# A change to a kernel

A Trainium2 kernel in raw Bass. Each change is traced through the code before it is run; then its result is given, and at the end why.

## The inputs

The reference program's inputs, by name, type and shape:

~~~text
x: float32 [1, 128, 256, 256]
L0_conv_nonbatched_bias: float32 [1, 8, 256, 256]
L0_conv_Wq: float32 [256, 256]
L0_conv_Wk: float32 [256, 256]
L0_conv_Wv: float32 [256, 256]
L0_conv_Wg: float32 [256, 256]
L0_conv_gating_bias: float32 [256]
L0_conv_Wo: float32 [256, 256]
L0_conv_bo: float32 [256]
L1_conv_mask: float32 [1, 128, 256]
L1_conv_nonbatched_bias: float32 [1, 8, 256, 256]
L1_conv_w_qkv: float32 [768, 256]
L1_conv_w_gate: float32 [256, 256]
L1_conv_gating_bias: float32 [256]
L1_conv_w_o: float32 [256, 256]
L1_conv_b_o: float32 [256]
~~~

## The kernel

This version passes the check below. Parts that the changes do not touch are left out, as marked.

~~~python
import itertools
import concourse.bass as bass
import concourse.mybir as mybir
from contextlib import ExitStack
ROWS, TOK, CH, HEADS, HC = 128, 256, 256, 8, 32
P = 128
CT = CH // P
TT = TOK // P
HG = HEADS // 4
GROUP = 8
W_SCALE = 256.0
GATED_SCALE = 16.0
V_SCALE = GATED_SCALE / 2
SCALING = HC ** -0.5
COARSE = 2.0 ** 15
FINE = 8.0
MASK_ROW = 96
MAX_K = (96, 98)
EXP_K = 100
GN_EPS = 1e-5
# ... lines 21 to 26 stand in the diff
def place(h):
    return h % 4 * HG + h // 4
class Row:
    def __init__(self, layer, turns, off, unroll=UNROLL):
        self.layer, self.turns, self.off, self.unroll = layer, turns, off, unroll
    def plus(self, n):
        return Row(self.layer, self.turns, self.off + n, self.unroll)
    def active(self):
        return not isinstance(self.turns, int) or 0 <= self.off < ROWS
    def last(self):
        return isinstance(self.turns, int) and self.off == ROWS - 1
    def index(self):
        return self.turns * self.unroll + self.off
    def ring(self, n):
        return self.off % n
    def ring_slice(self, n):
        if isinstance(self.turns, int):
            return bass.ds(self.off % n, 1)
        return bass.ds((self.turns * self.unroll + (self.off + n)) % n, 1)
    def count(self, per_row, c):
        return self.turns * (self.unroll * per_row) + ((self.off + self.layer * ROWS) * per_row + c)
    def lap(self, n, per_lap, c):
        return self.turns * (self.unroll // n * per_lap) + ((self.off + self.layer * ROWS) // n * per_lap + c)
def slots(engine, layer, body, unroll=UNROLL):
    for s in range(-2, FIRST_LOOP):
        body(Row(layer, 0, s))
    with engine.Fori(FIRST_LOOP // unroll, LAST_LOOP // unroll) as turns:
        for u in range(unroll):
            body(Row(layer, turns, u, unroll))
    for s in range(LAST_LOOP, ROWS + 6):
        body(Row(layer, 0, s))
def wait(engine, sem, value, passed=None):
    if isinstance(value, int) and value <= 0:
        return
    engine.wait_ge(sem, value)
    if passed is not None and not isinstance(value, int):
        engine.sem_inc(passed, 1)
def build(nc, a, out):
    f32, f16 = mybir.dt.float32, mybir.dt.float16
    AXIS = mybir.AxisListType
    ALU, ACT = mybir.AluOpType, mybir.ActivationFunctionType
    x1 = nc.dram_tensor("layer0_out", (CH, ROWS * TOK), f32, kind="Internal").ap()
    mask_dram = nc.dram_tensor("mask_pieces", (ROWS, 2, TOK), f16, kind="Internal").ap()
    src = [a["xT"], x1]
    dst = [x1, out]
    ctx = ExitStack()
    with ctx:
        def sb(name, shape, dt):
            return ctx.enter_context(nc.sbuf_tensor(name, shape, dt))
        def sem(name):
            return ctx.enter_context(nc.semaphore(name))
        bias_q = sb("bias_q", [P, HEADS, TT, TOK], f32)
        bias_k = sb("bias_k", [P, HEADS, TT, TOK], f32)
        w_hi = [[sb(f"w_hi{l}{m}", [P, CT, CH], f16) for m in "qkvg"] for l in range(2)]
        w_lo = [[sb(f"w_lo{l}{m}", [P, CT, CH], f16) for m in "qkvg"] for l in range(2)]
        w_out_hi = [sb(f"w_out_hi{l}", [P, CT, CH], f16) for l in range(2)]
        w_out_lo = [sb(f"w_out_lo{l}", [P, CT, CH], f16) for l in range(2)]
        out_bias = sb("out_bias", [P, 2, CT], f32)
        gate_bias = sb("gate_bias", [P, 2, CT], f32)
        half_gate_bias = sb("half_gate_bias", [P, 2, CT], f32)
        group_avg = sb("group_avg", [P, P], f32)
        ident = sb("ident", [P, P], f32)
        ones = sb("ones", [P, HC], f32)
# ... lines 90 to 98 stand in the diff
        layer_sum = sb("layer_sum", [P, CT], f32)
# ... lines 100 to 105 stand in the diff
        rstd = sb("rstd", [P, CT], f32)
        shift_x = sb("shift_x", [P, CT], f32)
        x_in = sb("x_in", [P, 2, CT, TOK], f32)
        x_norm = sb("x_norm", [P, 2, CT, TOK], f32)
        x_hi = sb("x_hi", [P, 2, CT, TOK], f16)
        x_lo = sb("x_lo", [P, 2, CT, TOK], f16)
        qk_f32 = [sb(f"{m}_f32", [P, 2, HG, TOK], f32) for m in "qk"]
        qk_hi = [sb(f"{m}_hi", [P, 2, HG, TOK], f16) for m in "qk"]
        qk_lo = [sb(f"{m}_lo", [P, 2, HG, TOK], f16) for m in "qk"]
        stack = [sb(f"{m}_stack", [P, 4, HEADS, TOK], f16) for m in "qk"]
        v_sb = sb("v_sb", [P, 4, TT, CH], f32)
        gate_tanh = sb("gate_tanh", [P, 4, HG, TOK], f32)
# ... lines 118 to 126 left out
        gated = sb("gated", [P, 2, HG, TOK], f32)
        gated_hi = sb("gated_hi", [P, 2, HG, TOK], f16)
        gated_lo = sb("gated_lo", [P, 2, HG, TOK], f16)
        attn = sb("attn", [P, 2, CT, TOK], f32)
# ... lines 131 to 134 left out
        x_stat = [t.rearrange("p h t k -> p (h t k)").rearrange("p (i c t) -> p i c t", i=2, c=CT)[:, i]
                  for t in (probs[:, 1], bias_k[:, :, :, :]) for i in range(2)]
        def bank(name):
            return ctx.enter_context(nc.psum_tensor(name, [P, 2, TOK], f32))
        max_bank = [bank(f"max_bank{i}") for i in range(2)]
        exp_bank = [bank(f"exp_bank{i}") for i in range(2)]
        pa, pb = bank("proj_a"), bank("proj_b")
        av_bank, den_bank = bank("av_bank"), bank("den_bank")
        shift_ps = pb[0:HEADS * TT, 0, 0:P]
        sp_passed, pool_passed, act_passed, dve_passed = (sem(f"{e}_passed") for e in ("sp", "pool", "act", "dve"))
        const_in, w_in, mask_in = sem("const_in"), sem("w_in"), sem("mask_in")
        bias_q_in, bias_k_in = sem("bias_q_in"), sem("bias_k_in")
# ... lines 147 to 152 stand in the diff
        mask_step = sem("mask_step")
        norm_v, norm_c, norm_avg, norm_std = sem("norm_v"), sem("norm_c"), sem("norm_avg"), sem("norm_std")
        x_loaded = [sem(f"x_loaded{i}") for i in range(2)]
        x_norm_ready, x_hi_ready, x_lo_ready = sem("x_norm_ready"), sem("x_hi_ready"), sem("x_lo_ready")
        q_psum, k_psum, g_psum, v_psum = sem("q_psum"), sem("k_psum"), sem("g_psum"), sem("v_psum")
        qk_psum = [q_psum, k_psum]
        qk_hi_ready = [sem("q_hi_ready"), sem("k_hi_ready")]
        qk_f32_ready = [sem("q_f32_ready"), sem("k_f32_ready")]
        qk_lo_ready = [sem("q_lo_ready"), sem("k_lo_ready")]
        stack_in = [sem(f"stack_in{i}") for i in range(4)]
        STACK_INC = [6 * 16, 8 * 16]
        v_ready, gate_ready = sem("v_ready"), sem("gate_ready")
        max_psum, max_done = sem("max_psum"), sem("max_done")
        coarse_ready, fine_ready = sem("coarse_ready"), sem("fine_ready")
        shift_psum = sem("shift_psum")
        shift_in = [sem(f"shift_in{i}") for i in range(4)]
        SHIFT_INC = [2 * 16, 3 * 16]
        exp_psum, logits_ready = sem("exp_psum"), sem("logits_ready")
        probs_ready, sum_ready = sem("probs_ready"), sem("sum_ready")
        av_psum, den_psum = sem("av_psum"), sem("den_psum")
        avg_ready, den_left = sem("avg_ready"), sem("den_left")
        recip_part_ready, recip_ready = sem("recip_part_ready"), sem("recip_ready")
        gated_ready, out_psum = sem("gated_ready"), sem("out_psum")
        gated_hi_ready, gated_lo_ready = sem("gated_hi_ready"), sem("gated_lo_ready")
        res_in = [sem(f"res_in{i}") for i in range(2)]
        out_left = sem("out_left")
        y_ready, stats_ready, centre_ready = sem("y_ready"), sem("stats_ready"), sem("centre_ready")
        y_out = [sem(f"y_out{i}") for i in range(2)]
        def ring4_full(r, incs):
            inc = incs[r.layer]
            if not r.active():
                return 0
            return r.turns * inc + (r.off // 4 * inc + r.layer * (ROWS // 4) * incs[0] + inc)
        def stack_full(r):
            return ring4_full(r, STACK_INC)
        def shift_full(r):
            return ring4_full(r, SHIFT_INC)
        def channel_major(x, first, n):
            return x.rearrange("(c p) t -> p c t", p=P)[:, :, bass.ds(first, n)]
# ... lines 192 to 200 stand in the diff
                sp.dma_start(x_stat[i], channel_major(a["xT"], i * STAT_TOK, STAT_TOK)).then_inc(stat_in[i], 16)
            for l in range(2):
                for m in range(4):
                    sp.dma_start(w_stage[:, l, m], a["w_proj"][l, m].rearrange("(c p) e -> p c e", p=P)
                                 ).then_inc(w_in, 16)
                sp.dma_start(w_out_stage[:, l], a["w_out"][l].rearrange("(c p) e -> p c e", p=P)).then_inc(w_out_in, 16)
            sp.dma_start(mask_row[:, :], a["mask"]).then_inc(mask_in, 16)
            sp.dma_start(mask_bias[:, :, :], a["mask_k"]).then_inc(mask_in, 16)
            sp.dma_start(group_avg[:, :], a["group_avg"]).then_inc(const_in, 16)
            sp.dma_start(ident[:, :], a["ident"]).then_inc(const_in, 16)
            for i, n in enumerate(("L0_conv_gating_bias", "L1_conv_gating_bias")):
# ... lines 212 to 226 stand in the diff
            sp.wait_ge(mask_out, 16)
            sp.wait_ge(stack_init, 64)
            def load_bias_q(l):
                if l:
                    sp.wait_ge(max_done, 8 * ROWS)
                sp.dma_start(bias_q[:, :, :, :], a["bias_q"][l]).then_inc(bias_q_in, 16)
            def load_bias_k(l):
# ... lines 234 to 240 stand in the diff
                if s.active():
                    i = s.ring(4)
                    wait(sp, exp_psum, s.plus(-4).count(8, 8), sp_passed)
                    if l == 1:
                        sp.dma_start(stack[0][MASK_ROW:MASK_ROW + 2, i], a["q_rows"]).then_inc(stack_in[i], 16)
                        sp.dma_start(stack[1][MASK_ROW:MASK_ROW + 2, i],
                                     mask_dram[bass.ds(s.index(), 1)].rearrange("o r t -> (o r) t")
                                     .unsqueeze(1).broadcast_to([2, HEADS, TOK])).then_inc(stack_in[i], 16)
                r = s.plus(-2)
                if r.active():
                    i, b = r.ring(4), r.ring(2)
                    wait(sp, coarse_ready, r.count(1, 1), sp_passed)
# ... lines 253 to 255 left out
                    wait(sp, fine_ready, r.count(1, 1), sp_passed)
                    sp.dma_start(stack[0][MASK_ROW + 3:MASK_ROW + 4, i], fine[:, b]).then_inc(shift_in[i], 16)
                if s.active():
                    i, b = s.ring(4), s.ring(2)
                    for m, part, ready, where in ((0, qk_hi, qk_hi_ready, (0, 1)), (1, qk_hi, qk_hi_ready, (0, 2)),
                                                  (0, qk_lo, qk_lo_ready, (2,)), (1, qk_lo, qk_lo_ready, (1,))):
                        wait(sp, ready[m], s.count(1, 1), sp_passed)
                        for w in where:
                            sp.dma_start(stack[m][HC * w:HC * (w + 1), i], part[m][:, b]).then_inc(stack_in[i], 16)
                if isinstance(s.turns, int):
                    if l == 0 and s.off == -1:
                        load_bias_q(0)
                        load_bias_k(0)
                    if l == 0 and s.off == ROWS:
                        sp.wait_ge(x_norm_ready, ROWS)
                        for i in range(2):
                            sp.wait_ge(y_out[i], 16 * (ROWS // 2 - 4))
                            sp.dma_start(x_in[:, i], channel_major(x1, i * TOK, TOK)).then_inc(x_loaded[i], 16)
                    if l == 0 and s.off == ROWS + 1:
                        load_bias_q(1)
                    if l == 0 and s.off == ROWS + 2:
# ... lines 277 to 279 left out
            for i in range(2):
                sp.wait_ge(y_out[i], 16 * ROWS)
        @block.gpsimd
        def _(pool):
            scaled = itertools.count(1)
            def low_weights(stage, hi, lo):
                pool.tensor_scalar(stage, stage, W_SCALE, 1.0, ALU.mult, ALU.mult).then_inc(w_scaled, 1)
                pool.wait_ge(w_scaled, next(scaled))
                pool.tensor_tensor(lo[:, :, :], stage, hi[:, :, :], ALU.subtract).then_inc(w_lo_ready, 1)
# ... lines 289 to 293 left out
            for l in range(2):
                for m in range(4):
                    pool.wait_ge(w_hi_ready, 4 * l + m + 1)
                    low_weights(w_stage[:, l, m], w_hi[l][m], w_lo[l][m])
# ... lines 298 to 301 left out
            pool.tensor_scalar(half_gate_bias[:, :, :], gate_bias[:, :, :], 0.5, 1.0, ALU.mult, ALU.mult
                               ).then_inc(gate_bias_ready, 1)
            def slot(s):
                r = s.plus(-5)
                if r.active() and not r.last():
# ... lines 307 to 309 left out
                    pool.tensor_tensor(gated[:, b].rearrange("p g t -> p (g t)"), avg[:, :, :].rearrange("p g t -> p (g t)"),
                                       recip[:, :], ALU.mult).then_inc(gated_ready, 1)
                r = s.plus(-3)
                if r.active() and not r.last():
                    key_sum(r, 0)
                r = s.plus(-5)
                if r.active() and not r.last():
# ... lines 317 to 319 left out
                    pool.tensor_tensor(gated_lo[:, b], gated[:, b], gated_hi[:, b], ALU.subtract
# ... lines 321 to 325 left out
                if r.last():
# ... lines 327 to 330 left out
                if r.active():
# ... lines 332 to 336 left out
                    pool.tensor_tensor(x_lo[:, i], x_norm[:, i], x_hi[:, i], ALU.subtract).then_inc(x_lo_ready, 1)
                r = s.plus(-5)
                if r.active() and not r.last():
                    i = r.ring(2)
                    wait(pool, res_in[i], r.lap(2, 16, 16))
                    wait(pool, out_left, r.count(1, 1), pool_passed)
                    pool.tensor_tensor(y[:, i], y[:, i], attn[:, i], ALU.add).then_inc(y_ready, 1)
            def low_half(r, m):
                b = r.ring(2)
                wait(pool, qk_f32_ready[m], r.count(1, 1), pool_passed)
                wait(pool, qk_hi_ready[m], r.count(1, 1), pool_passed)
                q = r.plus(-2)
                wait(pool, stack_in[q.ring(4)], stack_full(q), pool_passed)
                pool.tensor_tensor(qk_lo[m][:, b], qk_f32[m][:, b], qk_hi[m][:, b], ALU.subtract
                                   ).then_inc(qk_lo_ready[m], 1)
            def key_sum(r, g):
                wait(pool, probs_ready, r.count(4, 2 * g + 2), pool_passed)
                wait(pool, den_psum, r.plus(-1).count(2, g + 1), pool_passed)
                pr = probs[:, r.ring(2), 4 * g:4 * (g + 1)]
                pool.tensor_tensor(probs_sum[:, g], pr[:, :, 0, :], pr[:, :, 1, :], ALU.add).then_inc(sum_ready, 1)
            for l in range(2):
# ... lines 358 to 363 stand in the diff
                    act.activation(w_hi[l][m][:, :, :], w_stage[:, l, m], ACT.Copy, scale=W_SCALE
                                   ).then_inc(w_hi_ready, 1)
            act.wait_ge(w_out_in, 32)
            for l in range(2):
                act.activation(w_out_hi[l][:, :, :], w_out_stage[:, l], ACT.Copy, scale=W_SCALE).then_inc(w_hi_ready, 1)
            def exponentials(r, g, tiles):
                l, i = r.layer, r.ring(2)
                if 0 in tiles:
                    wait(act, logits_ready, r.count(8, 4 * g + 4), act_passed)
                for t in tiles:
                    pr = probs[:, i, 4 * g:4 * (g + 1), t, :]
                    if l:
                        act.activation(pr, pr, ACT.Exp, bias=mask_bias[:, bass.ds(r.index(), 1), t]
# ... lines 377 to 393 left out
            def high_gated(r):
                if r.active():
# ... lines 396 to 398 left out
                    act.activation(gated_hi[:, b], gated[:, b], ACT.Copy).then_inc(gated_hi_ready, 1)
            def slot(s):
# ... lines 401 to 417 left out
                if r.active() and s.active():
                    i = r.ring(2)
                    wait(act, x_norm_ready, r.plus(-2).count(1, 1), act_passed)
                    act.dma_start(x_in[:, i], channel_major(src[l], r.index() * TOK, TOK)).then_inc(x_loaded[i], 16)
# ... lines 422 to 424 left out
                if r.active():
                    i = r.ring(2)
                    if r.off == 0 and isinstance(r.turns, int):
                        act.wait_ge(norm_v, 6 * (l + 1))
                        act.wait_ge(w_lo_ready, 10)
                    wait(act, x_lo_ready, r.plus(-2).count(1, 1))
                    act.wait_ge(x_loaded[i], r.lap(2, 16, 16))
                    for c in range(CT):
                        op = act.activation(x_norm[:, i, c], x_in[:, i, c], ACT.Identity,
                                            bias=shift_x[:, c:c + 1], scale=rstd[:, c:c + 1])
                    op.then_inc(x_norm_ready, 1)
                if s.active():
                    act.wait_ge(v_psum, s.count(1, 1))
                    wait(act, av_psum, s.plus(-4).count(2, 2))
                    act.activation(v_sb[:, s.ring(4)], pa[:, :, :], ACT.Copy, scale=V_SCALE / W_SCALE).then_inc(v_ready, 1)
                r = s.plus(-5)
                if r.active():
                    i = r.ring(2)
                    wait(act, y_out[i], r.plus(-2).lap(2, 16, 16), act_passed)
                    if l == 0:
                        wait(act, stats_ready, r.plus(-2).count(1, 1), act_passed)
                    act.dma_start(y[:, i], channel_major(src[l], r.index() * TOK, TOK)).then_inc(res_in[i], 16)
# ... lines 447 to 450 left out
                if r.active():
                    i = r.ring(2)
                    wait(act, y_ready, r.count(1, 1), act_passed)
                    act.dma_start(channel_major(dst[l], r.index() * TOK, TOK), y[:, i]).then_inc(y_out[i], 16)
# ... lines 455 to 458 left out
                if r.active() and l == 0:
                    i = r.ring(2)
                    if r.off == 0 and isinstance(r.turns, int):
                        act.wait_ge(centre_ready, 2)
                    wait(act, y_ready, r.count(1, 1))
                    for c in range(CT):
                        op = act.activation(attn[:, i, c], y[:, i, c], ACT.Square, bias=neg_centre[:, c:c + 1],
                                            accum_out=row_square[:, c, bass.ds(r.index(), 1)])
                    op.then_inc(stats_ready, 1)
                r = s.plus(1)
                if r.active():
                    i = r.ring(2)
                    act.wait_ge(x_norm_ready, r.count(1, 1))
# ... lines 472 to 477 stand in the diff
                    act.wait_ge(g_psum, s.count(1, 1))
                    wait(act, avg_ready, s.plus(-4).count(1, 1))
                    for g in range(HG):
                        op = act.activation(gate_tanh[:, s.ring(4), g], pb[:, g, :], ACT.Tanh,
                                            bias=half_gate_bias[:, l, g:g + 1], scale=0.5 / W_SCALE)
                    op.then_inc(gate_ready, 1)
                r = s.plus(-5)
                if r.active():
                    i = r.ring(2)
                    act.wait_ge(out_psum, r.count(1, 1))
                    wait(act, y_ready, r.plus(-2).count(1, 1))
                    if l == 0:
                        wait(act, stats_ready, r.plus(-2).count(1, 1))
                    else:
                        act.wait_ge(stats_ready, ROWS)
                    for c in range(CT):
                        kept = {"accum_out": row_sum[:, c, bass.ds(r.index(), 1)]} if l == 0 else {}
                        op = act.activation(attn[:, i, c], pa[:, c, :], ACT.Identity, bias=out_bias[:, l, c:c + 1],
                                            scale=1.0 / (W_SCALE * GATED_SCALE), **kept)
                    op.then_inc(out_left, 1)
                if l == 1 and isinstance(s.turns, int) and s.off == 1:
# ... lines 499 to 510 stand in the diff
                slots(act, l, slot)
# ... lines 512 to 527 stand in the diff
            op.then_inc(mask_step, 1)
            dve.wait_ge(mask_step, 1)
            dve.tensor_scalar(mask_pc[:, 0, :], mask_row[:, :], 1.0 / COARSE, None, ALU.mult).then_inc(mask_step, 1)
            dve.wait_ge(mask_step, 2)
            dve.scalar_tensor_tensor(out=mask_row[:, :], in0=mask_pc[:, 0, :], scalar=-COARSE, in1=mask_row[:, :],
# ... lines 533 to 562 stand in the diff
                    dve.wait_ge(centre_ready, 1)
                    dve.tensor_scalar(neg_centre[:, :], centre[:, :], -1.0, None, ALU.mult).then_inc(centre_ready, 1)
                dve.wait_ge(norm_avg, 2 * l + 1)
                dve.tensor_tensor(centred[:, :], pa[:, 0, 0:CT], mean_var[:, :, 0], ALU.subtract).then_inc(norm_v, 1)
                dve.tensor_scalar(neg_mean[:, :], pa[:, 0, 0:CT], -1.0, None, ALU.mult)
# ... lines 568 to 574 stand in the diff
                dve.reciprocal(rstd[:, :], std[:, :]).then_inc(norm_v, 1)
                dve.wait_ge(norm_v, 6 * l + 5)
                dve.tensor_tensor(shift_x[:, :], neg_mean[:, :], rstd[:, :], ALU.mult).then_inc(norm_v, 1)
            def maxima(r, h):
                i = r.ring(2)
                if h == 0 and isinstance(r.turns, int) and r.off == 0:
                    dve.wait_ge(bias_q_in, 16 * (r.layer + 1))
                wait(dve, max_psum, r.count(8, h + 1), dve_passed)
                for t in range(TT):
                    op = dve.tensor_tensor_reduce(out=max_bank[h % 2][:, t, :], in0=max_bank[h % 2][:, t, :],
                                                  in1=bias_q[:, h, t, :], scale=1.0 / FINE, scalar=-3.0e38,
                                                  op0=ALU.add, op1=ALU.max, accum_out=row_max[:, i, TT * place(h) + t:TT * place(h) + t + 1])
                op.then_inc(max_done, 1)
            def logits(r, h):
                if h == 0 and isinstance(r.turns, int) and r.off == 0:
# ... lines 590 to 593 left out
                dve.tensor_tensor(probs[:, r.ring(2), h], exp_bank[h % 2][:, :, :], bias_k[:, h], ALU.add
                                  ).then_inc(logits_ready, 1)
            def fine_shift(r):
                i = r.ring(2)
                dve.wait_ge(coarse_ready, r.count(1, 1))
                dve.scalar_tensor_tensor(out=fine[:, i], in0=coarse[:, i], scalar=COARSE / FINE, in1=shift_ps,
                                         op0=ALU.mult, op1=ALU.add).then_inc(fine_ready, 1)
            def gated_average(r):
                dve.wait_ge(av_psum, r.count(2, 2))
                wait(dve, gated_ready, r.plus(-1).count(1, 1))
                dve.scalar_tensor_tensor(out=avg[:, :, :], in0=gate_tanh[:, r.ring_slice(4)].rearrange(
                    "p o g t -> p (o g) t"), scalar=1.0,
                                         in1=av_bank[:, :, :], op0=ALU.add, op1=ALU.mult).then_inc(avg_ready, 1)
            def turn_denominator(r):
                dve.wait_ge(den_psum, r.count(2, 2))
                dve.transpose(den_turned[:, :], den_bank[:, :, :].rearrange("p g t -> p (g t)")).then_inc(den_left, 1)
# ... lines 610 to 618 left out
            def last_gated(r):
# ... lines 620 to 622 left out
                dve.tensor_tensor(gated[:, b].rearrange("p g t -> p (g t)"), avg[:, :, :].rearrange("p g t -> p (g t)"),
                                  recip[:, :], ALU.mult).then_inc(gated_ready, 1)
# ... lines 625 to 627 left out
                dve.tensor_tensor(gated_lo[:, b], gated[:, b], gated_hi[:, b], ALU.subtract).then_inc(gated_lo_ready, 1)
            def last_residual(r):
# ... lines 630 to 632 left out
                dve.wait_ge(out_left, r.count(1, 1))
                dve.tensor_tensor(y[:, i], y[:, i], attn[:, i], ALU.add).then_inc(y_ready, 1)
            def slot(s):
                l = s.layer
                for step in range(8):
                    if s.plus(-1).active():
                        maxima(s.plus(-1), step)
                    if step == 0 and s.plus(-2).active():
                        fine_shift(s.plus(-2))
                    if step == 5 and s.plus(-4).active():
                        gated_average(s.plus(-4))
                    h = (step + EXP_LAG) % 8
                    r = s.plus(-3 if step < 8 - EXP_LAG else -2)
# ... lines 646 to 648 left out
                    if step == 5 and r.active():
                        turn_denominator(r)
                    if step == 7 and r.active():
                        invert(r)
                        turn_reciprocal(r)
                    if step == 7 and r.last():
                        last_gated(r)
                    r = s.plus(-5)
                    if step == 7 and r.last():
                        last_residual(r)
            for l in range(2):
                normalisation(l)
                slots(dve, l, slot, 2)
        @block.tensor
        def _(pe):
# ... lines 664 to 674 stand in the diff
                        lhs, rhs = w[l][m][:, c, cut], x[:, b, c, :]
                    op = pe.matmul(ps[:, tile, :], lhs, rhs, start=(n == 0), stop=(n == len(terms) - 1))
                if last is not None:
                    op.then_inc(last, 1)
            def logits(r, h, of_max):
                i = r.ring(4)
                q, k = stack[0][:, i, place(h)], stack[1][:, i, place(h)]
                if of_max:
                    wait(pe, max_done, r.count(8, h - 1))
                    n, bank_, done = MAX_K[r.layer], max_bank[h % 2], max_psum
                    for t in range(TT):
                        op = pe.matmul(bank_[:, t, :], q[0:n, t * P:(t + 1) * P], k[0:n, :], start=True, stop=True)
# ... lines 687 to 692 left out
            def average(r):
                wait(pe, avg_ready, r.plus(-1).count(1, 1))
                pe.wait_ge(v_ready, r.count(1, 1))
                for g in range(HG):
                    pe.wait_ge(probs_ready, r.count(4, 2 * g + 2))
                    for t in range(TT):
                        for j in range(4):
                            h = 4 * g + j
                            op = pe.matmul(av_bank[HC * j:HC * (j + 1), g, :], v_sb[:, r.ring(4), t, HC * h:HC * (h + 1)],
# ... lines 702 to 704 left out
                for g in range(HG):
                    if not r.last():
                        pe.wait_ge(sum_ready, r.count(2, g + 1))
                    parts = ([probs[:, r.ring(2), 4 * g:4 * (g + 1), t, :] for t in range(TT)] if r.last()
                             else [probs_sum[:, g]])
                    for t, part in enumerate(parts):
                        for j in range(4):
                            op = pe.matmul(den_bank[HC * j:HC * (j + 1), g, :], ones[:, :], part[:, j, :],
# ... lines 713 to 730 left out
            def slot(s):
                for step in range(8):
                    r = s.plus(-1)
                    if r.active():
                        if step == 0:
                            i = r.ring(4)
                            pe.wait_ge(stack_in[i], stack_full(r))
                        logits(r, step, True)
                    h = (step + EXP_LAG) % 8
                    r = s.plus(-3 if step < 8 - EXP_LAG else -2)
                    if r.active():
                        if h == 0:
                            pe.wait_ge(shift_in[r.ring(4)], shift_full(r))
                        logits(r, h, False)
                    if step == 1 and s.active():
# ... lines 746 to 752 stand in the diff
                        wait(pe, gate_ready, s.plus(-1).count(1, 1))
                        wait(pe, fine_ready, s.plus(-2).count(1, 1))
                        project(s, 1, pb, 0, None)
                        project(s, 1, pb, 1, k_psum)
                    if step == 3 and s.active():
                        pe.wait_ge(qk_f32_ready[0], s.count(1, 1))
                        project(s, 2, pa, 0, None)
                    if step == 4 and s.active():
                        project(s, 2, pa, 1, v_psum)
                    if step == 5 and s.active():
                        pe.wait_ge(qk_f32_ready[1], s.count(1, 1))
# ... lines 764 to 766 left out
                    if step == 6 and r.active():
                        if s.active():
                            pe.wait_ge(v_ready, s.count(1, 1))
                        else:
                            pe.wait_ge(v_ready, (s.layer + 1) * ROWS)
                            wait(pe, out_left, r.plus(-1).count(1, 1))
                        pe.wait_ge(gated_lo_ready, r.count(1, 1))
                        output(r, 0)
                        output(r, 1)
                    r = s.plus(-3)
                    if step == 7 and r.active():
                        average(r)
# ... lines 779 to 789 stand in the diff
    import concourse.bacc as bacc
    from concourse.bass_utils import run_bass_kernel_spmd
    def get(name):
        return np.asarray(inputs[name])
    x = np.ascontiguousarray(get("x")[0].transpose(2, 0, 1).reshape(CH, ROWS * TOK))
    qkv = get("L1_conv_w_qkv").reshape(3, CH, CH)
    projections = [[get("L0_conv_Wq"), get("L0_conv_Wk"), get("L0_conv_Wv"), get("L0_conv_Wg")],
                   [qkv[0], qkv[1], qkv[2], get("L1_conv_w_gate")]]
    def by_channel(w):
        return w.T.reshape(CH, HG, 4, HC).transpose(0, 1, 3, 2).reshape(CH, CH)
    bias = np.stack([get("L0_conv_nonbatched_bias")[0], get("L1_conv_nonbatched_bias")[0]])
# ... lines 801 to 805 left out
    arrays = {
        "xT": x,
        "w_proj": np.stack([np.stack([by_channel(ws[0]), by_channel(ws[1]), ws[2].T, ws[3].T]) for ws in projections]),
        "w_out": np.stack([get("L0_conv_Wo").T, get("L1_conv_w_o").T]),
        "bias_q": bias.reshape(2, HEADS, TT, P, TOK).transpose(0, 3, 1, 2, 4),
        "bias_k": bias.reshape(2, HEADS, TOK, TT, P).transpose(0, 4, 1, 3, 2),
        "mask": mask,
        "mask_k": mask.reshape(ROWS, TT, P).transpose(2, 0, 1),
# ... lines 814 to 824 left out
    out = nc.dram_tensor("out", (CH, ROWS * TOK), mybir.dt.float32, kind="ExternalOutput").ap()
    build(nc, aps, out)
    r = run_bass_kernel_spmd(nc, [{"in_" + name: v for name, v in arrays.items()}], core_ids=[0])
    return np.ascontiguousarray(r.results[0]["out"].reshape(CH, ROWS, TOK).transpose(1, 2, 0))[None]
~~~

## The check

Each version is built for the chip and then run in the instruction-level simulator with its race detector on. The run must end, and the outputs must be finite and agree with the reference within bounds. A version can fail by a data race, a semaphore race, a deadlock, NaN or inf, wrong values, a read of memory that it has not written, or a refusal by the build. The simulator fills memory that was never written with NaN and refuses most reads of bytes that still belong to an earlier tile.

## Change 1, to the kernel above

~~~diff
--- before.py
+++ after.py
@@ -21,6 +21,7 @@
 STAT_TOK = 1024
 STAT_LOADS = ROWS * TOK // STAT_TOK
 STAT_BUFS = 4
+STAT_TURNS = STAT_LOADS // STAT_BUFS
 EXP_LAG = 4
 UNROLL = 4
 FIRST_LOOP, LAST_LOOP = 8, 124
@@ -90,9 +91,18 @@
         mask_bias = sb("mask_bias", [P, ROWS, TT], f32)
         mask_row = sb("mask_row", [P, TOK], f32)
         mask_pc = sb("mask_pc", [P, 2, TOK], f16)
-        stats = sb("stats", [P, CT, ROWS * TOK // 512, 6], f32)
+        stats = sb("stats", [P, CT, STAT_TURNS * (STAT_BUFS - 1) * (STAT_TOK // 512), 6], f32)
         row_sum = sb("row_sum", [P, CT, ROWS], f32)
         row_square = sb("row_square", [P, CT, ROWS], f32)
+        part_sum = sb("part_sum", [P, CT, STAT_TURNS], f32)
+        part_square = sb("part_square", [P, CT, STAT_TURNS], f32)
+        start_mv = sb("start_mv", [P, CT, 2], f32)
+        neg_start = sb("neg_start", [P, CT], f32)
+        act_mv = sb("act_mv", [P, CT, 2], f32)
+        early_mv = sb("early_mv", [P, CT, 2], f32)
+        late_mv = sb("late_mv", [P, CT, 2], f32)
+        both_mv = sb("both_mv", [P, CT, 2], f32)
+        delta = sb("delta", [P, CT, 2], f32)
         mean_x = sb("mean_x", [P, CT], f32)
         centre = sb("centre", [P, CT], f32)
         neg_centre = sb("neg_centre", [P, CT], f32)
@@ -100,6 +110,7 @@
         layer_square = sb("layer_square", [P, CT], f32)
         mean_var = sb("mean_var", [P, CT, 2], f32)
         centred = sb("centred", [P, CT], f32)
+        offset = sb("offset", [P, CT], f32)
         spread = sb("spread", [P, CT], f32)
         neg_mean = sb("neg_mean", [P, CT], f32)
         std = sb("std", [P, CT], f32)
@@ -147,6 +158,7 @@
         w_out_in = sem("w_out_in")
         stack_init, mask_out = sem("stack_init"), sem("mask_out")
         stat_in = [sem(f"stat_in{i}") for i in range(STAT_BUFS)]
+        act_stat, start_ready, part_ready, mix = sem("act_stat"), sem("start_ready"), sem("part_ready"), sem("mix")
         stat_used, w_hi_ready, w_lo_ready = sem("stat_used"), sem("w_hi_ready"), sem("w_lo_ready")
         w_scaled = sem("w_scaled")
         zeroed, mask_fine_ready, gate_bias_ready = sem("zeroed"), sem("mask_fine_ready"), sem("gate_bias_ready")
@@ -192,9 +204,14 @@
         block = ctx.enter_context(nc.Block())
         @block.sync
         def _(sp):
+            def stat_free(c, i):
+                if i == 0:
+                    wait(sp, act_stat, 4 * c, sp_passed)
+                else:
+                    wait(sp, stat_used, 3 * c + (i - 3), sp_passed)
             def load_stat(c):
                 for i in range(STAT_BUFS):
-                    wait(sp, stat_used, STAT_BUFS * c + (i + 1 - STAT_BUFS), sp_passed)
+                    stat_free(c, i)
                     sp.dma_start(x_stat[i], channel_major(a["xT"], c * (STAT_BUFS * STAT_TOK) + i * STAT_TOK, STAT_TOK)
                                  ).then_inc(stat_in[i], 16)
             for i in range(STAT_BUFS):
@@ -212,15 +229,20 @@
                 sp.dma_start(gate_bias[:, i, :], a[n]).then_inc(const_in, 16)
             for i, n in enumerate(("L0_conv_bo", "L1_conv_b_o")):
                 sp.dma_start(out_bias[:, i, :], a[n]).then_inc(const_in, 16)
-            with sp.Fori(1, 3) as c:
+            with sp.Fori(1, STAT_TURNS - 1) as c:
                 load_stat(c)
+            c = STAT_TURNS - 1
+            for i in range(STAT_BUFS):
+                stat_free(c, i)
+                first, part = (c * STAT_BUFS + i) * STAT_TOK, STAT_TOK // (2 if i == STAT_BUFS - 1 else 1)
+                for n in range(0, STAT_TOK, part):
+                    sp.dma_start(x_stat[i][:, :, n:n + part], channel_major(a["xT"], first + n, part)
+                                 ).then_inc(stat_in[i], 16)
+            for i in range(2):
+                sp.dma_start(x_in[:, i], channel_major(a["xT"], i * TOK, TOK)).then_inc(x_loaded[i], 16)
             sp.wait_ge(zeroed, 3)
             for i in range(4):
                 sp.dma_start(stack[1][MASK_ROW:MASK_ROW + 4, i], a["k_rows"]).then_inc(stack_init, 16)
-            for i in range(2):
-                sp.dma_start(x_in[:, i], channel_major(a["xT"], i * TOK, TOK)).then_inc(x_loaded[i], 16)
-            with sp.Fori(3, STAT_LOADS // STAT_BUFS) as c:
-                load_stat(c)
             sp.wait_ge(mask_step, 3)
             sp.dma_start(mask_dram.rearrange("b r t -> b (r t)"), mask_pc[:, :, :].rearrange("p r t -> p (r t)")
                          ).then_inc(mask_out, 16)
@@ -234,7 +256,8 @@
                 if l:
                     sp.wait_ge(logits_ready, 8 * ROWS)
                 else:
-                    sp.wait_ge(stat_used, STAT_LOADS)
+                    sp.wait_ge(stat_used, STAT_LOADS // STAT_BUFS * (STAT_BUFS - 1))
+                    sp.wait_ge(act_stat, 4 * STAT_TURNS)
                 sp.dma_start(bias_k[:, :, :, :], a["bias_k"][l]).then_inc(bias_k_in, 16)
             def slot(s):
                 l = s.layer
@@ -358,6 +381,18 @@
                 slots(pool, l, slot)
         @block.scalar
         def _(act):
+            scratch = [t.rearrange("p i c t -> p (i c t)") for t in (attn, y, gated, v_sb)]
+            def part_statistics(c, first):
+                act.wait_ge(stat_in[0], c * 16 + 16)
+                for k in range(4):
+                    ct, out_ = k % 2, scratch[k][:, 0:STAT_TOK]
+                    if not first:
+                        act.wait_ge(act_stat, c * 4 + (k - 3))
+                    acc = (part_sum if k < 2 else part_square)[:, ct, bass.ds(c, 1)]
+                    act.activation(out_, x_stat[0][:, ct], ACT.Identity if k < 2 else ACT.Square,
+                                   bias=neg_start[:, ct:ct + 1], accum_out=acc).then_inc(act_stat, 1)
+            act.wait_ge(start_ready, 2)
+            part_statistics(0, True)
             act.wait_ge(w_in, 16 * 8)
             for l in range(2):
                 for m in range(4):
@@ -472,6 +507,8 @@
                     wait(act, g_psum, r.plus(-2).count(1, 1))
                     wait(act, v_psum, r.plus(-2).count(1, 1))
                     act.activation(x_hi[:, i], x_norm[:, i], ACT.Copy).then_inc(x_hi_ready, 1)
+                    if r.off == 0 and isinstance(r.turns, int):
+                        act.preload_act_table_set("exp_and_others")
                 if s.active():
                     if s.off == 0 and isinstance(s.turns, int) and l == 0:
                         act.wait_ge(gate_bias_ready, 1)
@@ -499,12 +536,13 @@
                     for i in range(2):
                         act.wait_ge(y_out[i], 16 * (ROWS // 2))
                     act.wait_ge(stats_ready, ROWS)
+            with act.Fori(1, STAT_TURNS) as c:
+                part_statistics(c, False)
             for l in range(2):
                 act.preload_act_table_set("sqrt_and_others")
                 act.wait_ge(norm_avg, 2 * l + 2)
                 act.wait_ge(norm_v, 6 * l + 4)
                 act.activation(std[:, :], spread[:, :], ACT.Sqrt).then_inc(norm_std, 1)
-                act.preload_act_table_set("exp_and_others")
                 if l:
                     for i in range(2):
                         act.wait_ge(y_out[i], 16 * (ROWS // 2 - 2))
@@ -512,16 +550,43 @@
         @block.vector
         def _(dve):
             n = STAT_TOK // 512
-            def statistics(c):
-                for i in range(STAT_BUFS):
-                    dve.wait_ge(stat_in[i], c * 16 + 16)
-                    for ct in range(CT):
-                        for t in range(n):
-                            op = dve.bn_stats(stats[:, ct, bass.ds(c * (STAT_BUFS * n) + (i * n + t), 1), :],
-                                              x_stat[i][:, ct, t * 512:(t + 1) * 512])
-                    op.then_inc(stat_used, 1)
-            with dve.Fori(0, 3) as c:
-                statistics(c)
+            def statistics(c, i):
+                dve.wait_ge(stat_in[i], c * 16 + 16)
+                for ct in range(CT):
+                    for t in range(n):
+                        op = dve.bn_stats(stats[:, ct, bass.ds(c * (3 * n) + ((i - 1) * n + t), 1), :],
+                                          x_stat[i][:, ct, t * 512:(t + 1) * 512])
+                op.then_inc(stat_used, 1)
+            def aggregate(mv, first, last):
+                for ct in range(CT):
+                    op = dve.bn_aggr(mv[:, ct, :], stats[:, ct, first:last, :].rearrange("p a b -> p (a b)"))
+                return op
+            mixed = itertools.count(1)
+            def step_of(op):
+                op.then_inc(mix, 1)
+                dve.wait_ge(mix, next(mixed))
+            def combine(out_, a_, n_a, b_, n_b):
+                n_ = n_a + n_b
+                step_of(dve.tensor_tensor(delta[:, :, 0], b_[:, :, 0], a_[:, :, 0], ALU.subtract))
+                step_of(dve.scalar_tensor_tensor(out=out_[:, :, 0], in0=delta[:, :, 0], scalar=n_b / n_, in1=a_[:, :, 0],
+                                                 op0=ALU.mult, op1=ALU.add))
+                dve.tensor_scalar(delta[:, :, 1], a_[:, :, 1], n_a / n_, None, ALU.mult).then_inc(mix, 1)
+                next(mixed)
+                step_of(dve.tensor_tensor(delta[:, :, 0], delta[:, :, 0], delta[:, :, 0], ALU.mult))
+                step_of(dve.scalar_tensor_tensor(out=delta[:, :, 1], in0=b_[:, :, 1], scalar=n_b / n_, in1=delta[:, :, 1],
+                                                 op0=ALU.mult, op1=ALU.add))
+                return dve.scalar_tensor_tensor(out=out_[:, :, 1], in0=delta[:, :, 0], scalar=n_a * n_b / n_ ** 2,
+                                                in1=delta[:, :, 1], op0=ALU.mult, op1=ALU.add)
+            statistics(0, 1)
+            dve.wait_ge(stat_used, 1)
+            aggregate(start_mv, 0, n).then_inc(start_ready, 1)
+            dve.wait_ge(start_ready, 1)
+            dve.tensor_scalar(neg_start[:, :], start_mv[:, :, 0], -1.0, None, ALU.mult).then_inc(start_ready, 1)
+            statistics(0, 2)
+            statistics(0, 3)
+            with dve.Fori(1, 3) as c:
+                for i in range(1, STAT_BUFS):
+                    statistics(c, i)
             dve.wait_ge(mask_in, 32)
             for t in (mask_bias[:, :, :], mask_row[:, :]):
                 op = dve.tensor_scalar(t, t, -1.0, 1e9, ALU.add, ALU.mult)
@@ -533,30 +598,47 @@
                                      op0=ALU.mult, op1=ALU.add).then_inc(mask_fine_ready, 1)
             dve.wait_ge(mask_fine_ready, 1)
             dve.tensor_scalar(mask_pc[:, 1, :], mask_row[:, :], 1.0 / FINE, None, ALU.mult).then_inc(mask_step, 1)
-            with dve.Fori(3, STAT_LOADS // STAT_BUFS) as c:
-                statistics(c)
+            with dve.Fori(3, STAT_TURNS - 1) as c:
+                for i in range(1, STAT_BUFS):
+                    statistics(c, i)
+            c = STAT_TURNS - 1
+            statistics(c, 1)
+            dve.wait_ge(stat_used, 3 * c)
+            aggregate(early_mv, 0, 3 * n * c).then_inc(mix, 1)
+            next(mixed)
+            statistics(c, 2)
+            tokens = STAT_TURNS * STAT_TOK
+            dve.wait_ge(act_stat, 4 * STAT_TURNS)
+            dve.tensor_reduce(act_mv[:, :, 0], part_sum[:, :, :], AXIS.X, ALU.add)
+            step_of(dve.tensor_reduce(act_mv[:, :, 1], part_square[:, :, :], AXIS.X, ALU.add))
+            step_of(dve.tensor_scalar(act_mv[:, :, 0], act_mv[:, :, 0], 1.0 / tokens, None, ALU.mult))
+            step_of(dve.tensor_tensor(delta[:, :, 0], act_mv[:, :, 0], act_mv[:, :, 0], ALU.mult))
+            dve.scalar_tensor_tensor(out=act_mv[:, :, 1], in0=act_mv[:, :, 1], scalar=1.0 / tokens, in1=delta[:, :, 0],
+                                     op0=ALU.mult, op1=ALU.subtract)
+            step_of(dve.tensor_tensor(act_mv[:, :, 0], act_mv[:, :, 0], neg_start[:, :], ALU.subtract))
+            step_of(combine(both_mv, early_mv, 3 * c, act_mv, STAT_TURNS))
+            dve.wait_ge(stat_in[3], c * 16 + 16)
+            for t in range(n):
+                dve.wait_ge(stat_in[3], (c + t) * 16 + 16)
+                for ct in range(CT):
+                    op = dve.bn_stats(stats[:, ct, c * (3 * n) + (2 * n + t), :], x_stat[3][:, ct, t * 512:(t + 1) * 512])
+            op.then_inc(stat_used, 1)
             def normalisation(l):
                 if l:
-                    n = ROWS * TOK
-                    dve.wait_ge(stats_ready, ROWS)
-                    dve.tensor_reduce(layer_sum[:, :], row_sum[:, :, :], AXIS.X, ALU.add)
-                    dve.tensor_reduce(layer_square[:, :], row_square[:, :, :], AXIS.X, ALU.add).then_inc(centre_ready, 1)
+                    dve.wait_ge(out_left, ROWS)
+                    dve.tensor_reduce(layer_sum[:, :], row_sum[:, :, :], AXIS.X, ALU.add).then_inc(centre_ready, 1)
                     dve.wait_ge(centre_ready, 3)
-                    dve.tensor_scalar(layer_sum[:, :], layer_sum[:, :], 1.0 / n, None, ALU.mult).then_inc(centre_ready, 1)
+                    dve.tensor_scalar(layer_sum[:, :], layer_sum[:, :], 1.0 / (ROWS * TOK), None, ALU.mult).then_inc(centre_ready, 1)
                     dve.wait_ge(centre_ready, 4)
-                    dve.tensor_tensor(mean_var[:, :, 0], layer_sum[:, :], mean_x[:, :], ALU.add)
-                    dve.tensor_tensor(centred[:, :], layer_sum[:, :], out_bias[:, 0, :], ALU.subtract
+                    dve.tensor_tensor(mean_var[:, :, 0], layer_sum[:, :], mean_x[:, :], ALU.add).then_inc(norm_v, 1)
+                    dve.tensor_tensor(offset[:, :], layer_sum[:, :], out_bias[:, 0, :], ALU.subtract
                                       ).then_inc(centre_ready, 1)
                     dve.wait_ge(centre_ready, 5)
-                    dve.tensor_tensor(centred[:, :], centred[:, :], centred[:, :], ALU.mult).then_inc(centre_ready, 1)
-                    dve.wait_ge(centre_ready, 6)
-                    dve.scalar_tensor_tensor(out=mean_var[:, :, 1], in0=layer_square[:, :], scalar=1.0 / n,
-                                             in1=centred[:, :], op0=ALU.mult, op1=ALU.subtract).then_inc(norm_v, 1)
+                    dve.tensor_tensor(offset[:, :], offset[:, :], offset[:, :], ALU.mult).then_inc(centre_ready, 1)
                 else:
-                    dve.wait_ge(stat_used, STAT_LOADS)
-                    for c in range(CT):
-                        op = dve.bn_aggr(mean_var[:, c, :], stats[:, c, :, :].rearrange("p a b -> p (a b)"))
-                    op.then_inc(norm_v, 1)
+                    dve.wait_ge(stat_used, 3 * STAT_TURNS)
+                    step_of(aggregate(late_mv, 3 * n * (STAT_TURNS - 1), 3 * n * STAT_TURNS))
+                    combine(mean_var, both_mv, 3 * (STAT_TURNS - 1) + STAT_TURNS, late_mv, 3).then_inc(norm_v, 1)
                     dve.wait_ge(norm_v, 1)
                     dve.tensor_copy(mean_x[:, :], mean_var[:, :, 0])
                     dve.tensor_tensor(centre[:, :], mean_var[:, :, 0], out_bias[:, 0, :], ALU.add).then_inc(centre_ready, 1)
@@ -568,7 +650,16 @@
                 dve.wait_ge(norm_v, 6 * l + 2)
                 dve.tensor_tensor(centred[:, :], centred[:, :], centred[:, :], ALU.mult).then_inc(norm_v, 1)
                 dve.wait_ge(norm_v, 6 * l + 3)
-                dve.tensor_tensor(mean_var[:, :, 1], mean_var[:, :, 1], centred[:, :], ALU.add).then_inc(norm_c, 1)
+                if l:
+                    dve.wait_ge(centre_ready, 6)
+                    dve.tensor_tensor(centred[:, :], centred[:, :], offset[:, :], ALU.subtract).then_inc(centre_ready, 1)
+                    dve.wait_ge(stats_ready, ROWS)
+                    dve.tensor_reduce(layer_square[:, :], row_square[:, :, :], AXIS.X, ALU.add).then_inc(centre_ready, 1)
+                    dve.wait_ge(centre_ready, 8)
+                    dve.scalar_tensor_tensor(out=mean_var[:, :, 1], in0=layer_square[:, :], scalar=1.0 / (ROWS * TOK),
+                                             in1=centred[:, :], op0=ALU.mult, op1=ALU.add).then_inc(norm_c, 1)
+                else:
+                    dve.tensor_tensor(mean_var[:, :, 1], mean_var[:, :, 1], centred[:, :], ALU.add).then_inc(norm_c, 1)
                 dve.wait_ge(norm_avg, 2 * l + 2)
                 dve.tensor_scalar(spread[:, :], pb[:, 0, 0:CT], GN_EPS, None, ALU.add).then_inc(norm_v, 1)
                 dve.wait_ge(norm_std, l + 1)
@@ -664,11 +755,16 @@
             pe.wait_ge(const_in, 96)
             pe.wait_ge(zeroed, 3)
             pe.wait_ge(w_lo_ready, 10)
+            def keep_busy(n):
+                for _ in range(n):
+                    pe.matmul(den_bank[:, 0, :], w_hi[0][0][:, 0, 0:P], w_hi[0][0][:, 0, :], start=True, stop=True)
             def project(r, m, ps, tile, last):
                 l, b = r.layer, r.ring(2)
                 terms = [(w, x, c) for w, x in ((w_hi, x_hi), (w_lo, x_hi), (w_hi, x_lo)) for c in range(CT)]
                 cut = slice(tile * P, (tile + 1) * P)
                 for n, (w, x, c) in enumerate(terms):
+                    if m == 0 and tile == 0 and n == 4:
+                        pe.wait_ge(x_lo_ready, r.count(1, 1))
                     if m == 2:
                         lhs, rhs = x[:, b, c, cut], w[l][m][:, c, :]
                     else:
@@ -746,7 +842,6 @@
                         wait(pe, v_ready, s.plus(-1).count(1, 1))
                         wait(pe, out_left, s.plus(-6).count(1, 1))
                         pe.wait_ge(x_hi_ready, s.count(1, 1))
-                        pe.wait_ge(x_lo_ready, s.count(1, 1))
                         project(s, 0, pa, 0, None)
                         project(s, 0, pa, 1, q_psum)
                     if step == 2 and s.active():
@@ -779,11 +874,14 @@
                     r = s.plus(-1)
                     if step == 7 and r.active():
                         maxima_rows(r)
+                    if step == 7 and isinstance(s.turns, int) and s.off == 0:
+                        keep_busy(20)
             for l in range(2):
                 pe.wait_ge(norm_v, 6 * l + 1)
                 pe.matmul(pa[:, 0, 0:CT], group_avg[:, :], mean_var[:, :, 0], start=True, stop=True).then_inc(norm_avg, 1)
                 pe.wait_ge(norm_c, l + 1)
                 pe.matmul(pb[:, 0, 0:CT], group_avg[:, :], mean_var[:, :, 1], start=True, stop=True).then_inc(norm_avg, 1)
+                keep_busy(20)
                 slots(pe, l, slot)
 def kernel(**inputs):
     import numpy as np
~~~

### Trace

1. Hunks in order.
 - `STAT_TURNS` = 32 // 4 = 8.
 - `stats` shrinks to 8·3·2 = 48 entries per channel tile. Small tiles `part_sum` to `delta` and `offset` are added.
 - Semaphores `act_stat`, `start_ready`, `part_ready` and `mix` are added.
 - SP: `stat_free`, a loop over turns 1..6, and an unrolled turn 7 whose buffer 3 is loaded by two DMAs. The `x_in` loads move earlier. The `bias_k` wait changes.
 - ACT: `part_statistics` on `x_stat[0]` with scratch in `attn`, `y`, `gated` and `v_sb`. The exp table preload moves.
 - DVE: statistics on buffers 1..3, `combine`, a split last buffer, and a reordered layer-1 normalisation.
 - PE: `keep_busy` into `den_bank`, and a later `x_lo_ready` wait.

2. Does SP refill a buffer before its reader is done? For buffer 0, `wait(sp, act_stat, 4 * c, sp_passed)`: ACT adds 4 per turn, so turns 0..c-1 give 4c. For buffer i ≥ 1 the value is 3c + i − 3. DVE reaches 3(c−1)+i after buffer i of turn c−1, the same number. At c=1, i=1 that is 1; at c=4, i=2 it is 11; at c=7, i=3 it is 21. The refills are guarded.

3. Is the ACT scratch safe? `act.wait_ge(act_stat, c * 4 + (k - 3))`: at c=1, k=0 it asks for 1, the first activation of turn 0; at c=7, k=3 it asks for 28. Sizes: `attn` is 2·2·256 = 1024, `gated` is 1024, and `v_sb` holds 2048 of which 1024 are used. The printed later writers of these tiles follow the normalisation, which follows `dve.wait_ge(act_stat, 4 * STAT_TURNS)`. Whether `w_stage` or `w_out_stage` shares these bytes is in left-out lines; no verdict rests on it.

4. Who writes `neg_start` before ACT uses it? DVE aggregates stats 0:2 after `stat_used` 1, raises `start_ready` to 1, waits, negates and raises it to 2. ACT begins with `act.wait_ge(start_ready, 2)`. The producer is therefore ordered ahead of its reader.

5. Can startup deadlock? SP turn 1 needs `act_stat` 4 from ACT's first call. SP turn 2 needs 8, for which ACT must pass `w_in` and `w_out_in`, both DMAs issued before the SP loop. DVE after turn 2 waits on `mask_in`, also issued earlier. The `zeroed` and `mask_step` waits of SP now follow all stat loads, and no printed stat consumer waits on `stack_init` or `mask_out`. No cycle shows.

6. Are the stats indices and counts right? Turn 7: buffer 1 writes 42..43, buffer 2 writes 44..45, buffer 3 writes 42+4+t = 46, 47. `early_mv` takes 0:42 after `stat_used` 21, and `late_mv` takes 42:48 after 24. `stat_used` totals 3 + 18 + 3 = 24. The weights 21, 8 and 3 add to 32. ACT's mean is over 8·1024 tokens relative to the start mean, restored by subtracting `neg_start`. `combine` keeps `delta` slots apart, with `mix` waits between dependent operations. The arithmetic is sound.

7. Now the split load. At c = 7, i = 3, `part` is 512 and the loop runs n = 0, 512. Both DMAs end in `.then_inc(stat_in[i], 16)`, and no wait stands between them. `stat_free(7, 3)` asks for `stat_used` 21, so DVE consumed turn 6 and `stat_in[3]` stands at 7·16 = 112. The two DMAs take it to 144.

8. What does the reader ask for? `dve.wait_ge(stat_in[3], c * 16 + 16)` is 128. At t=0, `(c + t) * 16 + 16` is 128 again; at t=1 it is 144. The 144 wait needs all 32 increments and is sound. The 128 wait is an intermediate value of two DMAs in flight.

9. Does issue order on SP make 128 mean "first half landed"? The Trainium skill's DMA: Bandwidth & Descriptors page says completion is not FIFO per issuing engine. It also says that when two in-flight DMAs share a semaphore, a wait for the first 16 can pass because the second DMA's early engine completions fill the count. Here 9 of the first plus 7 of the second make 128 while seven engines' share of `x_stat[3][:, :, 0:512]` is missing. The t=0 `bn_stats` reads those bytes. Nothing else orders that read: the preceding `act_stat` 32 and `mix` waits concern other buffers.

10. Is this shape already present elsewhere? `w_in` waits 16·8, `const_in` 96, `mask_in` 32, `stack_init` 64, and `stack_full` and `shift_full` whole totals; `load_stat` has one load in flight per buffer. The partial wait is new with this change. It is a wait that increments of either DMA can meet.

11. Layer-1 semaphores. `centre_ready` runs 3 (sum), 4 (scaled), 5 (offset), 6 (square), 7 (centred − offset), 8 (square sum), matching waits 3, 4, 5, 6, 8. `norm_v` reaches 7 with the `mean_var[:, :, 0]` write, which PE awaits. `row_sum` is read after `out_left` 128, and `row_square` after `stats_ready` 128. The variance is E[(y−centre)²] − offset² + centred², as before. `pa` was drained by ACT before `out_left` reached 128.

12. `keep_busy` writes `den_bank[:, 0, :]`, 256 fp32 columns. Is a DVE read of it open? Before layer 1, PE waits `norm_v` 7, raised by DVE after its last `turn_denominator`; at s.off 0 this layer has no denominator row. `w_hi` is ready by `w_lo_ready` 10, since Pool waits `w_hi_ready` first. No collision.

13. `x_lo_ready` is now awaited at m = 0, tile 0, n = 4. Terms 4 and 5 are the first `x_lo` uses, and every later projection follows on PE. The `bias_k` load waits for 24 and 32, so both kinds of readers are finished. The exp preload at s = −1 precedes Tanh at s = 0; Identity and Copy between are filler in every table set.

14. Weighing: the counts, slots and banks close, apart from the partial wait on `stat_in[3]`. That conflict is in the program's structure, since both DMAs are outstanding under one semaphore, so a race detector should meet it at the 128 wait before any wrong number is compared. Stale data would be the later effect. The forecast is a semaphore race; the remaining doubt is whether the detector accepts two DMAs of one queue as ordered.

Verdict before the run: it fails with a semaphore race (chance of passing: 25 in 100).

### Result

The version failed with a semaphore race.

~~~text
SemaphoreRace: DVE (I-4298) waits for semaphore $115 stat_in3 >= 128, which can be met by SP (I-124) (incremented it to 128) and also by SP (I-125) (incremented it to 144): on hardware the wait may pass after either.
~~~

## Trying a fix

Steps 7 to 9 found this: I-124 and I-125 are the half loads of turn 7 that take stat_in3 to 128 and 144, and I-4298 is DVE's 128 wait. Each half needs its own count; the declared part_ready, which no printed line uses, can carry the second.

~~~diff
--- before.py
+++ after.py
@@ -238,5 +238,5 @@
                 for n in range(0, STAT_TOK, part):
                     sp.dma_start(x_stat[i][:, :, n:n + part], channel_major(a["xT"], first + n, part)
-                                 ).then_inc(stat_in[i], 16)
+                                 ).then_inc(part_ready if n else stat_in[i], 16)
             for i in range(2):
                 sp.dma_start(x_in[:, i], channel_major(a["xT"], i * TOK, TOK)).then_inc(x_loaded[i], 16)
@@ -620,5 +620,6 @@
             dve.wait_ge(stat_in[3], c * 16 + 16)
             for t in range(n):
-                dve.wait_ge(stat_in[3], (c + t) * 16 + 16)
+                if t:
+                    dve.wait_ge(part_ready, 16)
                 for ct in range(CT):
                     op = dve.bn_stats(stats[:, ct, c * (3 * n) + (2 * n + t), :], x_stat[3][:, ct, t * 512:(t + 1) * 512])
~~~

Only the first half now takes stat_in[3] from 112 to 128, and only the second takes part_ready from 0 to 16, so each wait has one DMA that can meet it. The split load stays. No tile or semaphore is added. What remains is a second fault behind the first, such as the ACT scratch sharing bytes with a weight stage in left-out lines, or the statistics arithmetic; the traced counts make that less likely than a pass. Chance of passing: 80 in 100.

The patched version passed the check.

The pass confirms that separate counts close the reported race and that no further fault was hidden for the check; the patched version was not run on a chip. It cures the fault and gives up nothing: the half loads still overlap, and `bn_stats` may start on the first.

## Why change 1 failed

The rule that decides the case is on the Trainium skill's DMA: Bandwidth & Descriptors page: one semaphore per in-flight slot, since a later DMA's engine increments can fill an earlier one's count. Before the change each turn made one load per buffer, and `wait(sp, stat_used, ...)` held back the next. By that page a chip could read stale data in the first half (not run).

The trace in hindsight. Steps 7 to 9 decided it, and they hold; the 9 + 7 split in step 9 is one possible mix, and it does sum to the 16 needed. Recounted, steps 2, 6, 11 and 13 hold: 3c + i − 3, a `stat_used` total of 24, `centre_ready` up to 8, and `x_lo` first used at n = 4. Step 3 set aside the place of `w_stage`, which is left out, and the verdict did not use it. The first result settles the doubt of step 14 for this case: the detector does not take the increments of these two DMAs from SP on `stat_in[3]` as ordered. Step 1 is wrong on one point, which the verdict did not use: the `x_in` loads move ahead of SP's `zeroed` wait, but they now come after the stat loads of turns 3 to 7, which they preceded before the change.

To carry over. When one load is split into several DMAs so that a reader can start on the first part, check that each part the reader waits for separately has its own semaphore, or that the later DMA's increments are ordered after the wait or after the increments that the wait counts; a count below the total of all DMAs in flight on one semaphore does not say which has landed.
